# A change to a kernel

A Trainium2 kernel in raw Bass. Each change is traced through the code before it is run; then its result is given, and at the end why.

## The inputs

From the reference program:

~~~python
kernel_name = 'mk_xattn_ffn_d1_seqx_r4_c83f6c'
~~~

The reference program's inputs, by name, type and shape:

~~~text
x: float32 [8, 256, 256]
ctx_1024: float32 [8, 120, 256]
mask_BxS2_bf1: bool [8, 120]
L0_xattn_Wq: float32 [256, 256]
L0_xattn_bq: float32 [256]
L0_xattn_Wkv: float32 [256, 512]
L0_xattn_bkv: float32 [512]
L0_xattn_Wp: float32 [256, 256]
L0_xattn_bp: float32 [256]
L0_ffn_ln1_g: float32 [256]
L0_ffn_ln1_b: float32 [256]
L0_ffn_w1: float32 [1024, 256]
L0_ffn_b1: float32 [1024]
L0_ffn_ln2_g: float32 [1024]
L0_ffn_ln2_b: float32 [1024]
L0_ffn_w2: float32 [256, 1024]
L0_ffn_b2: float32 [256]
~~~

## The kernel

This version passes the check below. Parts that the changes do not touch are left out, as marked.

~~~python
from contextlib import ExitStack
import concourse.bass as bass
from concourse import mybir
ALU = mybir.AluOpType
ACT = mybir.ActivationFunctionType
F32 = mybir.dt.float32
BF16 = mybir.dt.bfloat16
F16 = mybir.dt.float16
I32 = mybir.dt.int32
U8 = mybir.dt.uint8
X = mybir.AxisListType.X
XY = mybir.AxisListType.XY
P = 128
LN_EPS = 1e-5
CLIP = 1e-5
ROUND = 1.5 * 2.0 ** 23
SHIFT = 1536.0
MASKED = 2.0 ** 126
RSQRT_MAGIC = 1597463007.0
def xattn_ffn(nc, x, ctxT, mask, maskT, Wq, bqT, Wkv, bkT, bv, Wp, bp, g1, b1n, w1T, b1, g2, b2n, w2T, b2, out):
    B, T, D = x.shape
    S = ctxT.shape[2]
    HID = w1T.shape[1]
    HD = 16
    H = D // HD
    NT = T // P
    NK = D // P
    NH = HID // P
    CH = 4
    NC = H // CH
    NM = NC * NT
    NG = H // 2
    HC = HID // 512
    PARTS = ((0, 0), (0, 1), (0, 2), (1, 0), (1, 1), (2, 0))
    R = len(PARTS)
    ROWS = 4
    PAIR = 2
    VW = 2 * HD
    QUAD = 4
    NQ = H // QUAD
    ctx = ExitStack()
    with ctx:
        sb = lambda name, shape, dt=F32: ctx.enter_context(nc.sbuf_tensor(name, shape, dt))
        ps = lambda name: ctx.enter_context(nc.psum_tensor(name, [P, 512], F32))
        sem = lambda name: ctx.enter_context(nc.semaphore(name))
# ... lines 46 to 48 left out
        wp = sb("wp", [P, NK, D])
        w1q = sb("w1q", [P, NK, HID], BF16)
        w2q = sb("w2q", [P, NH, D], F16)
        ones_h = sb("ones_h", [P, P], F16)
        shift_share = sb("shift_share", [P, P], F16)
        w2_total = sb("w2_total", [P, D], F16)
        wraw = sb("wraw", [P, 2, NK * HID])
        wtmp = sb("wtmp", [P, NK * HID])
        wsum = sb("wsum", [P, 2])
        wmean = sb("wmean", [P, 2])
# ... lines 59 to 68 left out
        b1n_row = sb("b1n_row", [P, D])
        g2_row = sb("g2_row", [P, HID])
        b2n_row = sb("b2n_row", [P, HID])
        b1_f = sb("b1_f", [1, 2, HID])
        b1_part = sb("b1_part", [1, 3, HID], BF16)
        b1s = sb("b1s", [R, HID], BF16)
        mask_row_u8 = sb("mask_row_u8", [P, B * S], U8)
        mask_col_u8 = sb("mask_col_u8", [S, B], U8)
        mask_row = sb("mask_row", [P, B * S], BF16)
        mask_col = sb("mask_col", [S, B])
        ident = sb("ident", [P, P])
        ident_bf = sb("ident_bf", [P, P], BF16)
        ident_h = sb("ident_h", [P, P], F16)
        ones = sb("ones", [P, P])
        ones_bf = sb("ones_bf", [P, P], BF16)
        x_raw = [sb(f"x_raw{p}", [P, NT, D]) for p in two]
        xb = [sb(f"xb{p}", [P, NT, D]) for p in two]
        cT = [sb(f"cT{p}", [P, NK, S]) for p in two]
        st1 = sb("st1", [P, NT, 6])
        mv1 = sb("mv1", [P, NT, 2])
        var1, rs1, tmp1 = (sb(name, [P, NT]) for name in ("var1", "rs1", "tmp1"))
        xn = sb("xn", [P, NT, D])
        xnT = sb("xnT", [P, NK, T])
        q_f = [sb(f"q_f{p}", [P, NK, T]) for p in two]
        kz = [sb(f"kz{p}", [P, NK, PAIR, S]) for p in two]
        m_row = [sb(f"m_row{p}", [P, CH, T], BF16) for p in two]
        vaug = [sb(f"vaug{p}", [S, H, VW]) for p in two]
        negm = sb("negm", [P, NT, H])
        m_part = sb("m_part", [P, NT, 2 * H], BF16)
        mT = sb("mT", [2 * H, T], BF16)
        pT = sb("pT", [S, H, T])
        rden = sb("rden", [P, NT, H])
        o_sb = sb("o_sb", [P, NT, D])
        o_raw = sb("o_raw", [P, NQ, T])
        oT = sb("oT", [P, NT, NK, P])
        x1 = [sb(f"x1_{p}", [P, NT, D]) for p in two]
        x1b = [sb(f"x1b{n}", [P, NT, D]) for n in range(3)]
        st2 = sb("st2", [P, NT, 6])
        mv2 = sb("mv2", [P, NT, 2])
        var2, rs2, tmp2 = (sb(name, [P, NT]) for name in ("var2", "rs2", "tmp2"))
        h1 = sb("h1", [P, NT, D])
        amax1, unit1, sc1, deq1, inv1, rest1 = (sb(name, [P, NT]) for name in
                                               ("amax1", "unit1", "sc1", "deq1", "inv1", "rest1"))
        s_part = sb("s_part", [P, NT, R], BF16)
        q1h = sb("q1h", [P, NT, D], F16)
        q1b = sb("q1b", [P, NT, NK, P], BF16)
        sTb = sb("sTb", [R, NT, P], BF16)
        u = sb("u", [P, NT, HID])
        usum = sb("usum", [P, NT, HC])
        negmu = sb("negmu", [P, NT])
        junk = sb("junk", [P, NT, HID], BF16)
        usq = sb("usq", [P, NT])
        var3, rs3, tmp3 = (sb(name, [P, NT]) for name in ("var3", "rs3", "tmp3"))
        hh = sb("hh", [P, NT, HID])
        amax2, unit2, sc2 = (sb(name, [P, NT]) for name in ("amax2", "unit2", "sc2"))
        deq2 = [sb(f"deq2_{p}", [P, NT]) for p in two]
        q2h = sb("q2h", [P, NT, HID], F16)
        q2T = sb("q2T", [P, NT, NH, P], F16)
        y = [sb(f"y{p}", [P, NT, D]) for p in two]
        sc = [ps(f"ps_sc{j}") for j in range(ROWS)]
        pg = [ps("pg0"), ps("pg1")]
        pa = ps("pa")
        pb = ps("pb")
        s_wproj = sem("s_wproj")
        s_attn_rows = sem("s_attn_rows")
        s_ffn_rows = sem("s_ffn_rows")
        s_wp_in = sem("s_wp_in")
# ... lines 136 to 149 left out
        s_c = [sem(f"s_c_p{p}") for p in two]
        s_stat1 = sem("s_stat1")
        s_rs1 = sem("s_rs1")
        s_xn = sem("s_xn")
        s_xb = sem("s_xb")
        s_xnT_ps = sem("s_xnT_ps")
# ... lines 156 to 177 left out
        s_x1 = [sem(f"s_x1_{t}") for t in two]
        s_stat2 = sem("s_stat2")
        s_rs2 = sem("s_rs2")
        s_centre = sem("s_centre")
        s_h1 = sem("s_h1")
        s_scale1 = sem("s_scale1")
        s_q1h = sem("s_q1h")
# ... lines 185 to 190 left out
        s_mu = [sem(f"s_mu{t}") for t in two]
        s_usq = [sem(f"s_usq{t}") for t in two]
        s_rs3 = sem("s_rs3")
        s_hz = [sem(f"s_hz{t}") for t in two]
        s_hh = [sem(f"s_hh{t}") for t in two]
        s_q2h = [sem(f"s_q2h{t}") for t in two]
        s_q2T = [sem(f"s_q2T{t}") for t in two]
# ... lines 198 to 202 left out
        def wait(eng, s, value):
            if value > 0:
                eng.wait_ge(s, value)
        def at(b, stage, *args):
            if 0 <= b < B:
                stage(b, *args)
        class Chain:
            def __init__(self, eng, s, per, b):
                self.eng, self.s, self.per, self.b, self.k = eng, s, per, b, 0
            def done(self):
                wait(self.eng, self.s, self.per * self.b + self.k)
            def count(self, ins):
                ins.then_inc(self.s, 1)
                self.k += 1
            def step(self, ins):
                self.count(ins)
                self.done()
            def end(self):
                assert self.k == self.per, (self.k, self.per)
        row = lambda r: r[:, :].rearrange("p (o d) -> p o d", o=1).to_broadcast([P, NT, D])
        NEWTON = 3
        STATS = 2 * NT + 3
        POOL_ROOT = 4 * NEWTON
        DVE_ROOT = 3 + 3 * NEWTON
        SCALE_PARTS = 4
        BIASES = 3
        SCALE1 = 5
        HIDDEN = 5
        CONSTANTS_BUILT = 10
        MASKS_BUILT = 12
        STEPS = range(B + 8)
        block = ctx.enter_context(nc.Block())
        @block.sync
        def _(sp):
            def load(b):
                n = b + 2
                if n >= B:
                    return
                p = n % 2
                wait(sp, s_xn, b + 1)
                wait(sp, s_xb, b + 1)
                sp.dma_start(x_raw[p][:, :, :], x[n].rearrange("(t p) d -> p t d", p=P)).then_inc(s_x[p], 16)
                wait(sp, s_kv_ps, b + 1)
                sp.dma_start(cT[p][:, :, :], ctxT[n].rearrange("(k p) s -> p k s", p=P)).then_inc(s_c[p], 16)
            def maximum_rows(b):
                p = b % 2
                sp.wait_ge(s_mT, b + 1)
                wait(sp, s_skey, NG * (b - 1))
                for j in range(ROWS):
                    sp.dma_start(m_row[p][32 * j:32 * j + 2, :, :], mT[2 * CH * j:2 * CH * (j + 1), :]
                                 ).then_inc(s_mrow[p], 16)
            def hidden_T(b, t):
                sp.wait_ge(s_q2h[t], b + 1)
                wait(sp, s_g2[t], b)
                sp.dma_start_transpose(q2T[:, t, :, :], q2h[:, t, :]).then_inc(s_q2T[t], 16)
            def store(b, t):
                sp.wait_ge(s_y[t], b + 1)
                sp.dma_start(out[b, t * P:(t + 1) * P, :], y[b % 2][:, t, :]).then_inc(s_out[b % 2][t], 16)
# ... lines 261 to 276 left out
            sp.dma_start(wp[:, :, :], Wp.rearrange("(k p) n -> p k n", p=P)).then_inc(s_wp_in, 16)
            for dst, src in ((g1_row, g1), (b1n_row, b1n), (b2_row, b2), (g2_row, g2), (b2n_row, b2n)):
                sp.dma_start(dst[:, :], spread(src, dst.shape[1])).then_inc(s_ffn_rows, 16)
            def b1_rows():
                sp.wait_ge(s_b1_part, 5)
                for r, (_, j) in enumerate(PARTS):
                    sp.dma_start(b1s[r:r + 1, :], b1_part[0:1, j, :]).then_inc(s_b1s, 16)
            def step(i):
                at(i - 6, hidden_T, 1)
                at(i - 6, hidden_T, 0)
                if i == 3:
                    b1_rows()
                at(i - 1, maximum_rows)
                at(i - 8, store, 0)
                at(i, load)
                at(i - 7, store, 1)
            for i in STEPS:
                step(i)
            for p in two:
                for t in two:
                    sp.wait_ge(s_out[p][t], 16 * (B // 2))
        @block.gpsimd
        def _(pool):
            built = 0
            def build(ins):
                nonlocal built
                built += 1
                ins.then_inc(s_const, 1)
                pool.wait_ge(s_const, built)
            build(nc.gpsimd.memset(ident[:, :], 0.0))
            build(nc.gpsimd.affine_select(out=ident[:, :], in_=ident[:, :], compare_op=ALU.not_equal, fill=1.0,
                                          base=0, pattern=[[-1, P]], channel_multiplier=1))
            build(nc.gpsimd.tensor_scalar(ident_bf[:, :], ident[:, :], 1.0, 0.0, ALU.mult, ALU.add))
            build(nc.gpsimd.tensor_scalar(ident_h[:, :], ident[:, :], 1.0, 0.0, ALU.mult, ALU.add))
            build(nc.gpsimd.memset(ones[:, :], 1.0))
            build(nc.gpsimd.memset(ones_bf[:, :], 1.0))
            build(nc.gpsimd.memset(ones_h[:, :], 1.0))
            build(nc.gpsimd.memset(shift_share[:, :], -SHIFT / P))
            for p in two:
                build(nc.gpsimd.memset(vaug[p][:, :, HD:VW], 1.0))
            assert built == CONSTANTS_BUILT
            def masks():
                pool.wait_ge(s_mask, 16 * 2)
                build(nc.gpsimd.tensor_scalar(mask_row[:, :], mask_row_u8[:, :], MASKED, -MASKED, ALU.mult, ALU.add))
                build(nc.gpsimd.tensor_scalar(mask_col[:, :], mask_col_u8[:, :], MASKED, -MASKED, ALU.mult, ALU.add))
                assert built == MASKS_BUILT
            def b1_parts():
                def part(k, ins):
                    ins.then_inc(s_b1_part, 1)
                    pool.wait_ge(s_b1_part, k)
                pool.wait_ge(s_b1, 16)
                part(1, nc.gpsimd.tensor_scalar(b1_part[:, 0, :], b1_f[:, 0, :], 1.0, 0.0, ALU.mult, ALU.add))
                part(2, nc.gpsimd.tensor_tensor(b1_f[:, 1, :], b1_f[:, 0, :], b1_part[:, 0, :], ALU.subtract))
                part(3, nc.gpsimd.tensor_scalar(b1_part[:, 1, :], b1_f[:, 1, :], 1.0, 0.0, ALU.mult, ALU.add))
                part(4, nc.gpsimd.tensor_tensor(b1_f[:, 0, :], b1_f[:, 1, :], b1_part[:, 1, :], ALU.subtract))
                part(5, nc.gpsimd.tensor_scalar(b1_part[:, 2, :], b1_f[:, 0, :], 1.0, 0.0, ALU.mult, ALU.add))
            def newton(b, s, v, r, tmp):
                c = Chain(pool, s, POOL_ROOT, b)
                for _ in range(NEWTON):
                    c.step(nc.gpsimd.tensor_tensor(tmp[:, :], r[:, :], r[:, :], ALU.mult))
                    c.step(nc.gpsimd.tensor_tensor(tmp[:, :], tmp[:, :], v[:, :], ALU.mult))
                    c.step(nc.gpsimd.tensor_scalar(tmp[:, :], tmp[:, :], -0.5, 1.5, ALU.mult, ALU.add))
                    c.step(nc.gpsimd.tensor_tensor(r[:, :], r[:, :], tmp[:, :], ALU.mult))
                c.end()
            def input_root(b):
                pool.wait_ge(s_stat1, STATS * (b + 1))
                newton(b, s_rs1, var1, rs1, tmp1)
            def residual_input(b):
                p = b % 2
                pool.wait_ge(s_attn_rows, 16 * 2)
                pool.wait_ge(s_x[p], 16 * (b // 2 + 1))
                for t in two:
                    wait(pool, s_x1[t], b - 1)
                nc.gpsimd.tensor_tensor(xb[p][:, :, :], x_raw[p][:, :, :], row(bp_row), ALU.add).then_inc(s_xb, 1)
            def maximum_parts(b, t):
                wait(pool, s_mT_ps, b)
                pool.wait_ge(s_max, NM * b + NC * (t + 1))
                c = Chain(pool, s_mpart[t], 2, b)
                whole = negm[:, t, :].rearrange("p (j c) -> p j c", c=CH)
                parts = m_part[:, t, :].rearrange("p (j r c) -> p j r c", r=2, c=CH)
                c.step(nc.gpsimd.tensor_scalar(parts[:, :, 0, :], whole, 1.0, 0.0, ALU.mult, ALU.add))
                c.count(nc.gpsimd.tensor_tensor(parts[:, :, 1, :], whole, parts[:, :, 0, :], ALU.subtract))
                c.end()
            def x1_root(b):
                pool.wait_ge(s_stat2, STATS * (b + 1))
                newton(b, s_rs2, var2, rs2, tmp2)
            def scale_parts(b):
                pool.wait_ge(s_scale1, SCALE1 * (b + 1))
                for t in two:
                    wait(pool, s_q1T[t], b)
                c = Chain(pool, s_spart, SCALE_PARTS, b)
                wide = lambda a, n: a.rearrange("p (t o) -> p t o", o=1).to_broadcast([P, NT, n])
                c.step(nc.gpsimd.tensor_scalar(s_part[:, :, 0:3], wide(inv1[:, :], 3), 1.0, 0.0, ALU.mult, ALU.add))
                c.step(nc.gpsimd.tensor_tensor(rest1[:, :], inv1[:, :], s_part[:, :, 0], ALU.subtract))
                c.step(nc.gpsimd.tensor_scalar(s_part[:, :, 3:5], wide(rest1[:, :], 2), 1.0, 0.0, ALU.mult, ALU.add))
                c.step(nc.gpsimd.tensor_tensor(s_part[:, :, 5], rest1[:, :], s_part[:, :, 3], ALU.subtract))
                c.end()
            def second_bias(b):
                pool.wait_ge(s_ffn_rows, 16 * 5)
                for t in two:
                    pool.wait_ge(s_x1[t], b + 1)
                    wait(pool, s_y[t], b - 2)
                nc.gpsimd.tensor_tensor(x1b[b % 3][:, :, :], x1[b % 2][:, :, :], row(b2_row), ALU.add
                                        ).then_inc(s_x1b, 1)
            def quantise_hidden(b, t):
                pool.wait_ge(s_hh[t], HIDDEN * (b + 1))
                wait(pool, s_q2T[t], 16 * b)
                nc.gpsimd.tensor_scalar(q2h[:, t, :], hh[:, t, :], sc2[:, t:t + 1], SHIFT, ALU.mult, ALU.add
                                        ).then_inc(s_q2h[t], 1)
            def step(i):
                at(i - 5, scale_parts)
                at(i - 7, quantise_hidden, 1)
                at(i - 7, quantise_hidden, 0)
                if i == 3:
                    b1_parts()
                at(i - 4, x1_root)
                at(i - 2, residual_input)
                at(i - 2, maximum_parts, 0)
                if i == 1:
                    masks()
                at(i - 5, second_bias)
                at(i - 2, maximum_parts, 1)
                at(i, input_root)
            for i in STEPS:
                step(i)
        @block.scalar
        def _(act):
            def normalised_T(b):
                act.wait_ge(s_xnT_ps, b + 1)
                wait(act, s_q_ps, b)
                nc.scalar.activation(xnT[:, :, :].rearrange("p k t -> p (k t)"), pa[:, :], ACT.Copy).then_inc(s_xnT, 1)
            def queries(b):
                act.wait_ge(s_bias, BIASES)
                act.wait_ge(s_q_ps, b + 1)
                wait(act, s_skey, NG * (b - 1))
                for m in range(NK):
                    nc.scalar.activation(q_f[b % 2][:, m, :], pa[:, m * T:(m + 1) * T], ACT.Identity,
                                         bias=bq_col[:, m:m + 1], scale=HD ** -0.5).then_inc(s_qf, 1)
            def keys(b):
                act.wait_ge(s_bias, BIASES)
                act.wait_ge(s_kv_ps, b + 1)
                wait(act, s_skey, NG * (b - 1))
                for m in range(NK):
                    for e in range(PAIR):
                        nc.scalar.activation(kz[b % 2][:, m, e, :], pb[:, m * S:(m + 1) * S], ACT.Identity,
                                             bias=bk_col[:, e, m:m + 1], scale=side[:, e:e + 1]).then_inc(s_kf, 1)
            def maxima_T(b):
                p = b % 2
                act.wait_ge(s_mT_ps, b + 1)
                wait(act, s_mrow[1 - p], 16 * ROWS * ((b + 1) // 2))
                nc.scalar.activation(mT[:, :], pb[0:2 * H, 0:T // 2].bitcast(BF16), ACT.Copy).then_inc(s_mT, 1)
            def exponential(b, g):
                act.wait_ge(s_skey, NG * b + g + 1)
                wait(act, s_pv, NQ * (b - 1) + g // 2 + 1)
                nc.scalar.activation(pT[:, 2 * g:2 * g + 2, :].rearrange("s h t -> s (h t)"), sc[g % ROWS][0:S, :],
                                     ACT.Exp, bias=mask_col[:, b:b + 1]).then_inc(s_exp, 1)
            def values_raw(b, half):
                act.wait_ge(s_pv, NQ * b + 2 * half + 2)
                for s in s_ovT:
                    wait(act, s, b)
                nc.scalar.activation(o_raw[:, 2 * half:2 * half + 2, :].rearrange("p q t -> p (q t)"), pa[:, :],
                                     ACT.Copy).then_inc(s_oraw, 1)
            def output_T(b, t):
                act.wait_ge(s_oT_ps[t], b + 1)
                wait(act, s_wp[t], b)
                nc.scalar.activation(oT[:, t].rearrange("p k t -> p (k t)"), pb[:, 0:NK * P], ACT.Copy
                                     ).then_inc(s_oT[t], 1)
            def first_quantise(b):
                act.wait_ge(s_scale1, SCALE1 * (b + 1))
                for s in s_q1T:
                    wait(act, s, b)
                for t in range(NT):
                    last = nc.scalar.activation(q1h[:, t, :], h1[:, t, :], ACT.Copy, scale=sc1[:, t:t + 1], bias=SHIFT)
                last.then_inc(s_q1h, 1)
            def first_T(b, t):
                act.wait_ge(s_q1T[t], b + 1)
                for c in range(HC):
                    wait(act, s_g1[c], NT * (b - 1) + t + 1)
                nc.scalar.activation(q1b[:, t].rearrange("p k t -> p (k t)"), pb[:, 0:P].bitcast(F16), ACT.Copy,
                                     bias=-SHIFT).then_inc(s_q1b[t], 1)
                nc.scalar.activation(sTb[:, t, :], pb[0:R, P:P + P // 2].bitcast(BF16), ACT.Copy
                                     ).then_inc(s_q1b[t], 1)
            def gelu(b, t, c):
                act.wait_ge(s_g1[c], NT * b + t + 1)
                wait(act, s_hz[t], b)
                wait(act, s_usq[t], b)
                nc.scalar.activation(u[:, t, c * 512:(c + 1) * 512], pg[c][:, :], ACT.Gelu,
                                     scale=deq1[:, t:t + 1], accum_out=usum[:, t, c:c + 1]).then_inc(s_gelu[c], 1)
            def squares(b, t):
                act.wait_ge(s_mu[t], b + 1)
                wait(act, s_rs3, DVE_ROOT * (b - 1) + 1)
                wait(act, s_usq[t], b)
                nc.scalar.activation(junk[:, t, :], u[:, t, :], ACT.Square, bias=negmu[:, t:t + 1],
                                     accum_out=usq[:, t:t + 1]).then_inc(s_usq[t], 1)
            def second_weight_totals():
                act.wait_ge(s_w2_sum, 1)
                nc.scalar.activation(w2_total[:, :], pb[:, 0:D], ACT.Copy).then_inc(s_w2_total, 1)
            def step(i):
                at(i - 2, exponential, 1)
                at(i - 2, exponential, 2)
                at(i - 2, exponential, 3)
                at(i - 1, keys)
                at(i - 2, exponential, 4)
                at(i - 2, exponential, 5)
                at(i - 2, exponential, 6)
                at(i - 2, exponential, 7)
                at(i - 2, values_raw, 0)
                at(i - 4, first_T, 0)
                at(i - 5, squares, 1)
                at(i - 2, values_raw, 1)
                at(i - 5, squares, 0)
                at(i - 4, first_T, 1)
                at(i - 2, output_T, 0)
                at(i - 4, gelu, 0, 1)
                at(i - 4, gelu, 0, 0)
                at(i - 1, maxima_T)
                at(i - 4, gelu, 1, 0)
                at(i - 2, output_T, 1)
                at(i, normalised_T)
                at(i - 4, gelu, 1, 1)
                at(i - 3, first_quantise)
                at(i, queries)
                if i == 3:
                    second_weight_totals()
                at(i - 1, exponential, 0)
            act.wait_ge(s_const, CONSTANTS_BUILT)
            act.wait_ge(s_wproj, 16 * 4)
            for i in STEPS:
                step(i)
        @block.tensor
        def _(pe):
            readers = {}
            def claim(bank, s, count):
                if bank in readers:
                    pe.wait_ge(*readers[bank])
                readers[bank] = (s, count)
            def transposes_x(b):
                pe.wait_ge(s_xn, b + 1)
                claim("pa", s_xnT, b + 1)
                for t in range(NT):
                    for k in range(NK):
                        last = nc.tensor.transpose(pa[:, k * T + t * P:k * T + (t + 1) * P],
                                                   xn[:, t, k * P:(k + 1) * P], ident[:, :])
                last.then_inc(s_xnT_ps, 1)
            def queries(b):
                claim("pa", s_qf, NK * (b + 1))
                for m in range(NK):
                    for k in range(NK):
                        last = nc.tensor.matmul(pa[:, m * T:(m + 1) * T], wq[:, k, m * P:(m + 1) * P],
                                                xnT[:, k, :], start=(k == 0), stop=(k == NK - 1))
                last.then_inc(s_q_ps, 1)
# ... lines 528 to 539 left out
            def token_scores(b, t):
                p = b % 2
                pe.wait_ge(s_qf, NK * (b + 1))
                pe.wait_ge(s_kf, NK * PAIR * (b + 1))
                pe.wait_ge(s_const, MASKS_BUILT)
                tok = slice(t * P, (t + 1) * P)
                for j in range(ROWS):
# ... lines 547 to 558 left out
            def transposes_max(b):
                for t in range(NT):
                    pe.wait_ge(s_mpart[t], 2 * (b + 1))
                claim("pb", s_mT, b + 1)
                for t in range(NT):
                    last = nc.tensor.transpose(pb[0:2 * H, t * P // 2:(t + 1) * P // 2].bitcast(BF16),
                                               m_part[:, t, :], ident_bf[:, :])
                last.then_inc(s_mT_ps, 1)
# ... lines 567 to 592 left out
            def transposes_values(b, t):
                pe.wait_ge(s_oraw, 2 * (b + 1))
                claim("pa", s_o[t], b + 1)
                for q in range(NQ):
                    last = nc.tensor.transpose(pa[:, q * P:(q + 1) * P], o_raw[:, q, t * P:(t + 1) * P], ident[:, :])
                last.then_inc(s_ovT[t], 1)
            def transposes_out(b, t):
                pe.wait_ge(s_o[t], b + 1)
                claim("pb", s_x1[t], b + 1)
                for k in range(NK):
                    last = nc.tensor.transpose(pb[:, k * P:(k + 1) * P], o_sb[:, t, k * P:(k + 1) * P], ident[:, :])
                last.then_inc(s_oT_ps[t], 1)
            def project(b, t):
                pe.wait_ge(s_wp_in, 16)
                pe.wait_ge(s_oT[t], b + 1)
                for k in range(NK):
                    last = nc.tensor.matmul(pb[:, 256:256 + D], oT[:, t, k, :], wp[:, k, :],
                                            start=(k == 0), stop=(k == NK - 1))
                last.then_inc(s_wp[t], 1)
            def transposes_first(b, t):
                pe.wait_ge(s_q1h, b + 1)
                pe.wait_ge(s_spart, SCALE_PARTS * (b + 1))
                claim("pb", s_q1b[t], 2 * (b + 1))
                for k in range(NK):
                    nc.tensor.transpose(pb[:, k * P // 2:(k + 1) * P // 2].bitcast(F16), q1h[:, t, k * P:(k + 1) * P],
                                        ident_h[:, :])
                nc.tensor.transpose(pb[0:R, P:P + P // 2].bitcast(BF16), s_part[:, t, :],
                                    ident_bf[:, :]).then_inc(s_q1T[t], 1)
            def first_product(b, t, c):
                pe.wait_ge(s_wqt, 1)
                pe.wait_ge(s_b1s, 16 * R)
                pe.wait_ge(s_q1b[t], 2 * (b + 1))
                claim(f"pg{c}", s_gelu[c], NT * b + t + 1)
                cols = slice(c * 512, (c + 1) * 512)
                for k in range(NK):
                    nc.tensor.matmul(pg[c][:, :], q1b[:, t, k, :], w1q[:, k, cols], start=(k == 0), stop=False)
                nc.tensor.matmul(pg[c][:, :], sTb[:, t, :], b1s[:, cols], start=False, stop=True).then_inc(s_g1[c], 1)
            def second_weight_sums():
                pe.wait_ge(s_wqt, 2)
                claim("pb", s_w2_total, 1)
                for k in range(NH):
                    last = nc.tensor.matmul(pb[:, 0:D], ones_h[:, :], w2q[:, k, :], start=(k == 0), stop=(k == NH - 1))
                last.then_inc(s_w2_sum, 1)
            def second_product(b, t):
                pe.wait_ge(s_w2_total, 1)
                pe.wait_ge(s_q2T[t], 16 * (b + 1))
                claim(f"pg{t}", s_y[t], b + 1)
                for k in range(NH):
                    nc.tensor.matmul(pg[t][:, 0:D], q2T[:, t, k, :], w2q[:, k, :], start=(k == 0), stop=False)
                nc.tensor.matmul(pg[t][:, 0:D], shift_share[:, :], w2_total[:, :], start=False, stop=True
                                 ).then_inc(s_g2[t], 1)
            def weight_totals():
                pe.wait_ge(s_wabs, 2)
                claim("pb", s_wscale, 1)
                nc.tensor.matmul(pb[:, 0:2], ones[:, :], wsum[:, :], start=True, stop=True).then_inc(s_wtot, 1)
            def step(i):
                at(i - 2, transposes_out, 1)
                at(i, transposes_x)
                if i == 1:
                    weight_totals()
                at(i - 2, project, 1)
                at(i, queries)
                if i == 3:
                    second_weight_sums()
                at(i - 1, key_scores, 0)
                at(i - 6, second_product, 1)
                at(i, keys_values)
                at(i - 1, key_scores, 1)
                at(i - 1, values, 0)
                at(i - 6, second_product, 0)
                at(i - 1, values, 1)
                at(i - 3, transposes_first, 0)
                at(i, token_scores, 0)
                at(i - 1, values, 2)
                at(i - 3, transposes_first, 1)
                at(i - 1, values, 3)
                at(i - 3, first_product, 0, 1)
                at(i - 1, transposes_values, 0)
                at(i, token_scores, 1)
                at(i - 1, transposes_out, 0)
                at(i - 3, first_product, 0, 0)
                at(i - 1, project, 0)
                at(i - 1, transposes_values, 1)
                at(i - 3, first_product, 1, 0)
                at(i, transposes_max)
                at(i - 3, first_product, 1, 1)
            pe.wait_ge(s_const, CONSTANTS_BUILT)
            pe.wait_ge(s_wproj, 16 * 4)
            for i in STEPS:
                step(i)
        @block.vector
        def _(dve):
            def statistics(b, src, st, mv, v, r, tmp, s, mul, add):
                c = Chain(dve, s, STATS, b)
                for t in range(NT):
                    c.count(nc.vector.bn_stats(st[:, t, :], src[:, t, :]))
                for t in range(NT):
                    wait(dve, s, STATS * b + t + 1)
                    c.count(nc.vector.bn_aggr(mv[:, t, :], st[:, t, :]))
                c.done()
                c.step(nc.vector.tensor_scalar(v[:, :], mv[:, :, 1], mul, add, ALU.mult, ALU.add))
                for k in range(2):
                    if k:
                        c.done()
                    c.count(guess(k, v, r, tmp))
                c.end()
            def guess(k, v, r, tmp):
                if k == 0:
                    return nc.vector.tensor_scalar(tmp[:, :].bitcast(I32), v[:, :].bitcast(I32), 1, None,
                                                   ALU.logical_shift_right)
                return nc.vector.tensor_scalar(r[:, :].bitcast(I32), tmp[:, :].bitcast(I32), -1.0, RSQRT_MAGIC,
                                               ALU.mult, ALU.add)
            def input_statistics(b):
                dve.wait_ge(s_x[b % 2], 16 * (b // 2 + 1))
                wait(dve, s_rs1, POOL_ROOT * b)
                statistics(b, x_raw[b % 2], st1, mv1, var1, rs1, tmp1, s_stat1, 1.0, LN_EPS)
            def normalise(b):
                dve.wait_ge(s_rs1, POOL_ROOT * (b + 1))
                wait(dve, s_xnT_ps, b)
                for t in range(NT):
                    last = nc.vector.tensor_scalar(xn[:, t, :], x_raw[b % 2][:, t, :], mv1[:, t, 0:1], rs1[:, t:t + 1],
                                                   ALU.subtract, ALU.mult)
                last.then_inc(s_xn, 1)
            def values_bias(b):
                dve.wait_ge(s_attn_rows, 16 * 2)
                dve.wait_ge(s_kv_ps, b + 1)
                dve.wait_ge(s_kf, NK * PAIR * (b + 1))
                wait(dve, s_pv, NQ * (b - 1))
                nc.vector.tensor_tensor(vaug[b % 2][:, :, 0:HD],
                                        pb[0:S, 256:256 + D].rearrange("s (h d) -> s h d", h=H),
                                        bv_row[0:S, :].rearrange("s (h d) -> s h d", h=H), ALU.add).then_inc(s_v, 1)
            def maximum(b, n):
                t, j = divmod(n, ROWS)
                if j == 0:
                    wait(dve, s_mpart[t], 2 * b)
                dve.wait_ge(s_stok, NM * b + n + 1)
                nc.vector.tensor_reduce(negm[:, t, j * CH:(j + 1) * CH],
                                        sc[j][:, 0:CH * S].rearrange("p (h s) -> p h s", h=CH), X, ALU.max,
                                        negate=True).then_inc(s_max, 1)
            def attention_output(b, t):
                dve.wait_ge(s_ovT[t], b + 1)
                wait(dve, s_oT_ps[t], b)
                acc = pa[:, 0:H * VW].rearrange("p (h v) -> p h v", h=H)
                nc.vector.reciprocal(rden[:, t, :], acc[:, :, HD]).then_inc(s_rden[t], 1)
                dve.wait_ge(s_rden[t], b + 1)
                nc.vector.tensor_tensor(o_sb[:, t, :].rearrange("p (h d) -> p h d", h=H), acc[:, :, 0:HD],
                                        rden[:, t, :].rearrange("p (h o) -> p h o", o=1).to_broadcast([P, H, HD]),
                                        ALU.mult).then_inc(s_o[t], 1)
            def first_residual(b, t):
                dve.wait_ge(s_wp[t], b + 1)
                dve.wait_ge(s_xb, b + 1)
                wait(dve, s_x1b, b - 1)
                nc.vector.tensor_tensor(x1[b % 2][:, t, :], pb[:, 256:256 + D], xb[b % 2][:, t, :], ALU.add
                                        ).then_inc(s_x1[t], 1)
            def x1_statistics(b):
                for t in two:
                    dve.wait_ge(s_x1[t], b + 1)
                wait(dve, s_rs2, POOL_ROOT * b)
                statistics(b, x1[b % 2], st2, mv2, var2, rs2, tmp2, s_stat2, 1.0 + LN_EPS, LN_EPS * LN_EPS)
            def centre(b):
                wait(dve, s_q1h, b)
                dve.wait_ge(s_ffn_rows, 16 * 5)
                dve.wait_ge(s_stat2, STATS * (b + 1))
                for t in range(NT):
                    last = nc.vector.scalar_tensor_tensor(h1[:, t, :], x1[b % 2][:, t, :], mv2[:, t, 0:1],
                                                          g1_row[:, :], ALU.subtract, ALU.mult)
                last.then_inc(s_centre, 1)
            def first_normalise(b):
                dve.wait_ge(s_centre, b + 1)
                dve.wait_ge(s_rs2, POOL_ROOT * (b + 1))
                for t in range(NT):
                    last = nc.vector.scalar_tensor_tensor(h1[:, t, :], h1[:, t, :], rs2[:, t:t + 1], b1n_row[:, :],
                                                          ALU.mult, ALU.add)
                last.then_inc(s_h1, 1)
            def first_scale(b):
                dve.wait_ge(s_wscale, 2)
                dve.wait_ge(s_h1, b + 1)
                c = Chain(dve, s_scale1, SCALE1, b)
                c.step(nc.vector.tensor_reduce(amax1[:, :], h1[:, :, :], X, ALU.max, apply_absolute_value=True))
                c.step(nc.vector.tensor_scalar(unit1[:, :], amax1[:, :], CLIP, 1.0 / 127.0, ALU.max, ALU.mult))
                wait(dve, s_q1h, b)
                c.step(nc.vector.reciprocal(sc1[:, :], unit1[:, :]))
                for s in s_gelu:
                    wait(dve, s, NT * b)
                c.count(nc.vector.tensor_scalar(deq1[:, :], unit1[:, :], wmean[:, 0:1], None, ALU.mult))
                wait(dve, s_spart, SCALE_PARTS * b)
                c.count(nc.vector.tensor_scalar(inv1[:, :], sc1[:, :], wscale[:, 0:1], None, ALU.mult))
                c.end()
            def hidden_mean(b, t):
                for s in s_gelu:
                    dve.wait_ge(s, NT * b + t + 1)
                wait(dve, s_usq[t], b)
                nc.vector.tensor_scalar(negmu[:, t:t + 1], usum[:, t, 0:1], usum[:, t, 1:2], -1.0 / HID,
                                        ALU.add, ALU.mult).then_inc(s_mu[t], 1)
            def hidden_centre(b, t):
                dve.wait_ge(s_mu[t], b + 1)
                wait(dve, s_q2h[t], b)
                nc.vector.scalar_tensor_tensor(hh[:, t, :], u[:, t, :], negmu[:, t:t + 1], g2_row[:, :],
                                               ALU.add, ALU.mult).then_inc(s_hz[t], 1)
            def hidden_root(b):
                for s in s_usq:
                    dve.wait_ge(s, b + 1)
                c = Chain(dve, s_rs3, DVE_ROOT, b)
                c.step(nc.vector.tensor_scalar(var3[:, :], usq[:, :], 1.0 / HID, LN_EPS, ALU.mult, ALU.add))
                for k in range(2):
                    c.step(guess(k, var3, rs3, tmp3))
                for _ in range(NEWTON):
                    c.step(nc.vector.scalar_tensor_tensor(tmp3[:, :], rs3[:, :], -0.5, var3[:, :], ALU.mult, ALU.mult))
                    c.step(nc.vector.tensor_tensor(tmp3[:, :], tmp3[:, :], rs3[:, :], ALU.mult))
                    c.step(nc.vector.scalar_tensor_tensor(rs3[:, :], tmp3[:, :], 1.5, rs3[:, :], ALU.add, ALU.mult))
                c.end()
            def hidden_normalise(b, t):
                dve.wait_ge(s_rs3, DVE_ROOT * (b + 1))
                dve.wait_ge(s_hz[t], b + 1)
                nc.vector.scalar_tensor_tensor(hh[:, t, :], hh[:, t, :], rs3[:, t:t + 1], b2n_row[:, :],
                                               ALU.mult, ALU.add).then_inc(s_hh[t], 1)
            def hidden_scale(b, t):
                col = slice(t, t + 1)
                c = Chain(dve, s_hh[t], HIDDEN, b)
                c.k = 1
                c.done()
                c.step(nc.vector.tensor_reduce(amax2[:, col], hh[:, t, :], X, ALU.max, apply_absolute_value=True))
                c.step(nc.vector.tensor_scalar(unit2[:, col], amax2[:, col], CLIP, 1.0 / 127.0, ALU.max, ALU.mult))
                wait(dve, s_q2h[t], b)
                c.count(nc.vector.reciprocal(sc2[:, col], unit2[:, col]))
                c.count(nc.vector.tensor_scalar(deq2[b % 2][:, col], unit2[:, col], wmean[:, 1:2], None, ALU.mult))
                c.end()
            def second_residual(b, t):
                dve.wait_ge(s_hh[t], HIDDEN * (b + 1))
                dve.wait_ge(s_g2[t], b + 1)
                dve.wait_ge(s_x1b, b + 1)
                wait(dve, s_out[b % 2][t], 16 * (b // 2))
                nc.vector.scalar_tensor_tensor(y[b % 2][:, t, :], pg[t][:, 0:D], deq2[b % 2][:, t:t + 1],
                                               x1b[b % 3][:, t, :], ALU.mult, ALU.add).then_inc(s_y[t], 1)
            def weight_sums(n):
                dve.wait_ge(s_wraw[n], 16)
                nc.vector.tensor_reduce(wsum[:, n:n + 1], wraw[:, n, :], X, ALU.add,
                                        apply_absolute_value=True).then_inc(s_wabs, 1)
            def weight_scales():
                def link(k, ins):
                    ins.then_inc(s_wscale, 1)
                    dve.wait_ge(s_wscale, k)
                dve.wait_ge(s_wtot, 1)
                link(1, nc.vector.tensor_scalar(wmean[:, :], pb[:, 0:2], 1.0 / (D * HID), CLIP, ALU.mult, ALU.max))
                link(2, nc.vector.reciprocal(wscale[:, :], wmean[:, :]))
            def ternary_weights(n):
# ... lines 839 to 842 left out
                dve.wait_ge(s_wtern, 2 * n + 1)
                nc.vector.tensor_scalar(wtmp[:, :], wtmp[:, :], -1.0, ROUND, ALU.max, ALU.add).then_inc(s_wtern, 1)
                dve.wait_ge(s_wtern, 2 * n + 2)
                nc.vector.tensor_scalar(dst[:, :, :].rearrange("p k n -> p (k n)"), wtmp[:, :], -ROUND, None,
                                        ALU.add).then_inc(s_wqt, 1)
            def attention_biases():
                dve.wait_ge(s_const, CONSTANTS_BUILT)
                nc.vector.tensor_reduce(side[:, :], ident[:, :].rearrange("p (a e i) -> p e a i", a=ROWS, e=PAIR),
                                        XY, ALU.add).then_inc(s_side, 1)
                dve.wait_ge(s_side, 1)
                dve.wait_ge(s_wproj, 16 * 4)
                nc.vector.tensor_scalar(bq_col[:, :], bq_raw[:, :], HD ** -0.5, None, ALU.mult).then_inc(s_bias, 1)
                for e in range(PAIR):
                    nc.vector.tensor_scalar(bk_col[:, e, :], bk_raw[:, :], side[:, e:e + 1], None, ALU.mult
                                            ).then_inc(s_bias, 1)
            def step(i):
                at(i - 4, first_normalise)
                at(i, input_statistics)
                if i == 2:
                    weight_scales()
                at(i - 6, hidden_normalise, 1)
                at(i - 4, first_scale)
                if i == 2:
                    ternary_weights(0)
                at(i - 6, hidden_normalise, 0)
                at(i - 3, first_residual, 1)
                at(i - 6, hidden_scale, 1)
                at(i - 6, hidden_scale, 0)
                if i == 1:
                    weight_sums(1)
                at(i - 3, x1_statistics)
                at(i - 5, hidden_mean, 0)
                at(i - 5, hidden_mean, 1)
                at(i, normalise)
                at(i - 7, second_residual, 1)
                at(i - 3, centre)
                at(i - 1, values_bias)
                at(i - 7, second_residual, 0)
                at(i - 5, hidden_centre, 0)
                if i == 0:
                    attention_biases()
                    weight_sums(0)
                at(i - 1, maximum, 0)
                at(i - 5, hidden_centre, 1)
                at(i - 1, maximum, 1)
                at(i - 1, maximum, 2)
                at(i - 1, maximum, 3)
                at(i - 2, attention_output, 0)
                at(i - 1, maximum, 4)
                at(i - 1, maximum, 5)
                at(i - 1, maximum, 6)
                at(i - 5, hidden_root)
                at(i - 1, maximum, 7)
                at(i - 2, first_residual, 0)
                at(i - 2, attention_output, 1)
                if i == 2:
                    ternary_weights(1)
            for i in STEPS:
                step(i)
def kernel(**inputs):
    import numpy as _np
    import concourse.bacc as _bacc
    from concourse import mybir as _mybir
    from concourse.bass_utils import run_bass_kernel_spmd as _run
    mask = _np.asarray(inputs["mask_BxS2_bf1"]).view(_np.uint8)
    bq, bkv = _np.asarray(inputs["L0_xattn_bq"]), _np.asarray(inputs["L0_xattn_bkv"])
# ... lines 909 to 922 left out
    for name, value in laid_out.items():
        a = _np.ascontiguousarray(value)
        arrays[f"in_{name}"] = a
        args.append(nc.dram_tensor(f"in_{name}", a.shape, _mybir.dt.from_np(a.dtype), kind="ExternalInput").ap())
    out = nc.dram_tensor("out_0", arrays["in_x"].shape, _mybir.dt.float32, kind="ExternalOutput").ap()
    xattn_ffn(nc, *args, out)
    r = _run(nc, [arrays], core_ids=[0])
    return r.results[0]["out_0"]
~~~

## The check

Each version is built for the chip and then run in the instruction-level simulator with its race detector on. The run must end, and the outputs must be finite and agree with the reference within bounds. A version can fail by a data race, a semaphore race, a deadlock, NaN or inf, wrong values, a read of memory that it has not written, or a refusal by the build. The simulator fills memory that was never written with NaN and refuses most reads of bytes that still belong to an earlier tile.

## Change 1, to the kernel above

~~~diff
--- before.py
+++ after.py
@@ -6,7 +6,6 @@
 F32 = mybir.dt.float32
 BF16 = mybir.dt.bfloat16
 F16 = mybir.dt.float16
-I32 = mybir.dt.int32
 U8 = mybir.dt.uint8
 X = mybir.AxisListType.X
 XY = mybir.AxisListType.XY
@@ -16,7 +15,6 @@
 ROUND = 1.5 * 2.0 ** 23
 SHIFT = 1536.0
 MASKED = 2.0 ** 126
-RSQRT_MAGIC = 1597463007.0
 def xattn_ffn(nc, x, ctxT, mask, maskT, Wq, bqT, Wkv, bkT, bv, Wp, bp, g1, b1n, w1T, b1, g2, b2n, w2T, b2, out):
     B, T, D = x.shape
     S = ctxT.shape[2]
@@ -86,7 +84,8 @@
         cT = [sb(f"cT{p}", [P, NK, S]) for p in two]
         st1 = sb("st1", [P, NT, 6])
         mv1 = sb("mv1", [P, NT, 2])
-        var1, rs1, tmp1 = (sb(name, [P, NT]) for name in ("var1", "rs1", "tmp1"))
+        var1, rs1 = (sb(name, [P, NT]) for name in ("var1", "rs1"))
+        minus_half = sb("minus_half", [P, NT])
         xn = sb("xn", [P, NT, D])
         xnT = sb("xnT", [P, NK, T])
         q_f = [sb(f"q_f{p}", [P, NK, T]) for p in two]
@@ -105,7 +104,7 @@
         x1b = [sb(f"x1b{n}", [P, NT, D]) for n in range(3)]
         st2 = sb("st2", [P, NT, 6])
         mv2 = sb("mv2", [P, NT, 2])
-        var2, rs2, tmp2 = (sb(name, [P, NT]) for name in ("var2", "rs2", "tmp2"))
+        var2, rs2 = (sb(name, [P, NT]) for name in ("var2", "rs2"))
         h1 = sb("h1", [P, NT, D])
         amax1, unit1, sc1, deq1, inv1, rest1 = (sb(name, [P, NT]) for name in
                                                ("amax1", "unit1", "sc1", "deq1", "inv1", "rest1"))
@@ -118,7 +117,7 @@
         negmu = sb("negmu", [P, NT])
         junk = sb("junk", [P, NT, HID], BF16)
         usq = sb("usq", [P, NT])
-        var3, rs3, tmp3 = (sb(name, [P, NT]) for name in ("var3", "rs3", "tmp3"))
+        var3, rs3 = (sb(name, [P, NT]) for name in ("var3", "rs3"))
         hh = sb("hh", [P, NT, HID])
         amax2, unit2, sc2 = (sb(name, [P, NT]) for name in ("amax2", "unit2", "sc2"))
         deq2 = [sb(f"deq2_{p}", [P, NT]) for p in two]
@@ -220,16 +219,14 @@
             def end(self):
                 assert self.k == self.per, (self.k, self.per)
         row = lambda r: r[:, :].rearrange("p (o d) -> p o d", o=1).to_broadcast([P, NT, D])
-        NEWTON = 3
-        STATS = 2 * NT + 3
-        POOL_ROOT = 4 * NEWTON
-        DVE_ROOT = 3 + 3 * NEWTON
+        STATS = 2 * NT
+        ROOT = 2
         SCALE_PARTS = 4
         BIASES = 3
         SCALE1 = 5
         HIDDEN = 5
-        CONSTANTS_BUILT = 10
-        MASKS_BUILT = 12
+        CONSTANTS_BUILT = 11
+        MASKS_BUILT = 13
         STEPS = range(B + 8)
         block = ctx.enter_context(nc.Block())
         @block.sync
@@ -309,6 +306,7 @@
             build(nc.gpsimd.tensor_scalar(ident_bf[:, :], ident[:, :], 1.0, 0.0, ALU.mult, ALU.add))
             build(nc.gpsimd.tensor_scalar(ident_h[:, :], ident[:, :], 1.0, 0.0, ALU.mult, ALU.add))
             build(nc.gpsimd.memset(ones[:, :], 1.0))
+            build(nc.gpsimd.memset(minus_half[:, :], -0.5))
             build(nc.gpsimd.memset(ones_bf[:, :], 1.0))
             build(nc.gpsimd.memset(ones_h[:, :], 1.0))
             build(nc.gpsimd.memset(shift_share[:, :], -SHIFT / P))
@@ -330,17 +328,15 @@
                 part(3, nc.gpsimd.tensor_scalar(b1_part[:, 1, :], b1_f[:, 1, :], 1.0, 0.0, ALU.mult, ALU.add))
                 part(4, nc.gpsimd.tensor_tensor(b1_f[:, 0, :], b1_f[:, 1, :], b1_part[:, 1, :], ALU.subtract))
                 part(5, nc.gpsimd.tensor_scalar(b1_part[:, 2, :], b1_f[:, 0, :], 1.0, 0.0, ALU.mult, ALU.add))
-            def newton(b, s, v, r, tmp):
-                c = Chain(pool, s, POOL_ROOT, b)
-                for _ in range(NEWTON):
-                    c.step(nc.gpsimd.tensor_tensor(tmp[:, :], r[:, :], r[:, :], ALU.mult))
-                    c.step(nc.gpsimd.tensor_tensor(tmp[:, :], tmp[:, :], v[:, :], ALU.mult))
-                    c.step(nc.gpsimd.tensor_scalar(tmp[:, :], tmp[:, :], -0.5, 1.5, ALU.mult, ALU.add))
-                    c.step(nc.gpsimd.tensor_tensor(r[:, :], r[:, :], tmp[:, :], ALU.mult))
+            def root(b, s, raw, v, r, mul, add):
+                c = Chain(pool, s, ROOT, b)
+                c.step(nc.gpsimd.tensor_scalar(v[:, :], raw, mul, add, ALU.mult, ALU.add))
+                c.count(nc.gpsimd.tensor_tensor(r[:, :], v[:, :], minus_half[:, :], ALU.pow))
                 c.end()
             def input_root(b):
                 pool.wait_ge(s_stat1, STATS * (b + 1))
-                newton(b, s_rs1, var1, rs1, tmp1)
+                wait(pool, s_xn, b)
+                root(b, s_rs1, mv1[:, :, 1], var1, rs1, 1.0, LN_EPS)
             def residual_input(b):
                 p = b % 2
                 pool.wait_ge(s_attn_rows, 16 * 2)
@@ -359,7 +355,14 @@
                 c.end()
             def x1_root(b):
                 pool.wait_ge(s_stat2, STATS * (b + 1))
-                newton(b, s_rs2, var2, rs2, tmp2)
+                wait(pool, s_h1, b)
+                root(b, s_rs2, mv2[:, :, 1], var2, rs2, 1.0 + LN_EPS, LN_EPS * LN_EPS)
+            def hidden_root(b):
+                for s in s_usq:
+                    pool.wait_ge(s, b + 1)
+                for s in s_hh:
+                    wait(pool, s, HIDDEN * (b - 1) + 1)
+                root(b, s_rs3, usq[:, :], var3, rs3, 1.0 / HID, LN_EPS)
             def scale_parts(b):
                 pool.wait_ge(s_scale1, SCALE1 * (b + 1))
                 for t in two:
@@ -396,6 +399,7 @@
                     masks()
                 at(i - 5, second_bias)
                 at(i - 2, maximum_parts, 1)
+                at(i - 5, hidden_root)
                 at(i, input_root)
             for i in STEPS:
                 step(i)
@@ -464,7 +468,7 @@
                                      scale=deq1[:, t:t + 1], accum_out=usum[:, t, c:c + 1]).then_inc(s_gelu[c], 1)
             def squares(b, t):
                 act.wait_ge(s_mu[t], b + 1)
-                wait(act, s_rs3, DVE_ROOT * (b - 1) + 1)
+                wait(act, s_rs3, ROOT * (b - 1) + 1)
                 wait(act, s_usq[t], b)
                 nc.scalar.activation(junk[:, t, :], u[:, t, :], ACT.Square, bias=negmu[:, t:t + 1],
                                      accum_out=usq[:, t:t + 1]).then_inc(s_usq[t], 1)
@@ -682,32 +686,20 @@
                 step(i)
         @block.vector
         def _(dve):
-            def statistics(b, src, st, mv, v, r, tmp, s, mul, add):
+            def statistics(b, src, st, mv, s):
                 c = Chain(dve, s, STATS, b)
                 for t in range(NT):
                     c.count(nc.vector.bn_stats(st[:, t, :], src[:, t, :]))
                 for t in range(NT):
                     wait(dve, s, STATS * b + t + 1)
                     c.count(nc.vector.bn_aggr(mv[:, t, :], st[:, t, :]))
-                c.done()
-                c.step(nc.vector.tensor_scalar(v[:, :], mv[:, :, 1], mul, add, ALU.mult, ALU.add))
-                for k in range(2):
-                    if k:
-                        c.done()
-                    c.count(guess(k, v, r, tmp))
                 c.end()
-            def guess(k, v, r, tmp):
-                if k == 0:
-                    return nc.vector.tensor_scalar(tmp[:, :].bitcast(I32), v[:, :].bitcast(I32), 1, None,
-                                                   ALU.logical_shift_right)
-                return nc.vector.tensor_scalar(r[:, :].bitcast(I32), tmp[:, :].bitcast(I32), -1.0, RSQRT_MAGIC,
-                                               ALU.mult, ALU.add)
             def input_statistics(b):
                 dve.wait_ge(s_x[b % 2], 16 * (b // 2 + 1))
-                wait(dve, s_rs1, POOL_ROOT * b)
-                statistics(b, x_raw[b % 2], st1, mv1, var1, rs1, tmp1, s_stat1, 1.0, LN_EPS)
+                wait(dve, s_rs1, ROOT * b)
+                statistics(b, x_raw[b % 2], st1, mv1, s_stat1)
             def normalise(b):
-                dve.wait_ge(s_rs1, POOL_ROOT * (b + 1))
+                dve.wait_ge(s_rs1, ROOT * (b + 1))
                 wait(dve, s_xnT_ps, b)
                 for t in range(NT):
                     last = nc.vector.tensor_scalar(xn[:, t, :], x_raw[b % 2][:, t, :], mv1[:, t, 0:1], rs1[:, t:t + 1],
@@ -747,8 +739,8 @@
             def x1_statistics(b):
                 for t in two:
                     dve.wait_ge(s_x1[t], b + 1)
-                wait(dve, s_rs2, POOL_ROOT * b)
-                statistics(b, x1[b % 2], st2, mv2, var2, rs2, tmp2, s_stat2, 1.0 + LN_EPS, LN_EPS * LN_EPS)
+                wait(dve, s_rs2, ROOT * b)
+                statistics(b, x1[b % 2], st2, mv2, s_stat2)
             def centre(b):
                 wait(dve, s_q1h, b)
                 dve.wait_ge(s_ffn_rows, 16 * 5)
@@ -759,7 +751,7 @@
                 last.then_inc(s_centre, 1)
             def first_normalise(b):
                 dve.wait_ge(s_centre, b + 1)
-                dve.wait_ge(s_rs2, POOL_ROOT * (b + 1))
+                dve.wait_ge(s_rs2, ROOT * (b + 1))
                 for t in range(NT):
                     last = nc.vector.scalar_tensor_tensor(h1[:, t, :], h1[:, t, :], rs2[:, t:t + 1], b1n_row[:, :],
                                                           ALU.mult, ALU.add)
@@ -789,20 +781,8 @@
                 wait(dve, s_q2h[t], b)
                 nc.vector.scalar_tensor_tensor(hh[:, t, :], u[:, t, :], negmu[:, t:t + 1], g2_row[:, :],
                                                ALU.add, ALU.mult).then_inc(s_hz[t], 1)
-            def hidden_root(b):
-                for s in s_usq:
-                    dve.wait_ge(s, b + 1)
-                c = Chain(dve, s_rs3, DVE_ROOT, b)
-                c.step(nc.vector.tensor_scalar(var3[:, :], usq[:, :], 1.0 / HID, LN_EPS, ALU.mult, ALU.add))
-                for k in range(2):
-                    c.step(guess(k, var3, rs3, tmp3))
-                for _ in range(NEWTON):
-                    c.step(nc.vector.scalar_tensor_tensor(tmp3[:, :], rs3[:, :], -0.5, var3[:, :], ALU.mult, ALU.mult))
-                    c.step(nc.vector.tensor_tensor(tmp3[:, :], tmp3[:, :], rs3[:, :], ALU.mult))
-                    c.step(nc.vector.scalar_tensor_tensor(rs3[:, :], tmp3[:, :], 1.5, rs3[:, :], ALU.add, ALU.mult))
-                c.end()
             def hidden_normalise(b, t):
-                dve.wait_ge(s_rs3, DVE_ROOT * (b + 1))
+                dve.wait_ge(s_rs3, ROOT * (b + 1))
                 dve.wait_ge(s_hz[t], b + 1)
                 nc.vector.scalar_tensor_tensor(hh[:, t, :], hh[:, t, :], rs3[:, t:t + 1], b2n_row[:, :],
                                                ALU.mult, ALU.add).then_inc(s_hh[t], 1)
@@ -891,7 +871,6 @@
                 at(i - 1, maximum, 4)
                 at(i - 1, maximum, 5)
                 at(i - 1, maximum, 6)
-                at(i - 5, hidden_root)
                 at(i - 1, maximum, 7)
                 at(i - 2, first_residual, 0)
                 at(i - 2, attention_output, 1)
~~~

### Trace

**Step 1. The diff, in its order.**
- `I32` and `RSQRT_MAGIC` go.
- `tmp1`, `tmp2`, `tmp3` go; `minus_half` [P, NT] float32 is new.
- `STATS` goes from 2*NT+3 to 2*NT. `POOL_ROOT` and `DVE_ROOT` are replaced by `ROOT = 2`. `CONSTANTS_BUILT` becomes 11 and `MASKS_BUILT` 13.
- gpsimd adds a memset of `minus_half`.
- `newton` becomes `root`: one `tensor_scalar` into v, one `tensor_tensor` with `ALU.pow` into r.
- `input_root` and `x1_root` gain waits on `s_xn` and `s_h1`, and read `mv1[:, :, 1]` and `mv2[:, :, 1]`.
- `hidden_root` moves from vector to gpsimd, waits on `s_usq` and `s_hh`, and increments `s_rs3`. It stands in the gpsimd step at `i - 5`, between `maximum_parts, 1` and `input_root`.
- scalar `squares` waits for `ROOT * (b - 1) + 1`.
- vector `statistics` loses the variance and the guess; vector's waits on `s_rs1`, `s_rs2` and `s_rs3` use `ROOT`.

**Step 2. Constants.** NT = 2, since `two` and NT are used alike, so `STATS` is 4. The builds are ident, affine_select, ident_bf, ident_h, ones, minus_half, ones_bf, ones_h and shift_share, nine, plus two vaug: 11. Two masks make 13. Both asserts hold. Each build is followed by `pool.wait_ge(s_const, built)`, so `minus_half` has landed before any pow on that engine.

**Step 3. Operands.** All root operands are float32 in SBUF, [128, 2]; none is in PSUM, which GpSimd cannot reach. `mv1[:, :, 1]` has an 8-byte step and is element-aligned. The Trainium skill does not say whether GpSimd accepts pow in `tensor_tensor`. That stays open and is no finding by itself.

**Step 4. Can `s_rs1` be met by the wrong increment?** At b = 0 the tensor_scalar gives 1 and `c.step` waits for 1, then pow gives 2. At b = 1 the wait is for 3, which needs the old 2 plus the new one. A middle b waits for 2b+1, and the last b for 2(B-1)+1. `normalise(b)` waits for 2(b+1), reached only after pow. Counts agree.

**Step 5. Does `root(b)` overwrite `rs1` or `var1` early?** `wait(pool, s_xn, b)` needs `normalise(b-1)`, which itself waited for `s_rs1` >= 2b. Both the old reader of `rs1` and the old pow reading `var1` are therefore done. `mv1` is rewritten by `input_statistics(b+1)` only after `wait(dve, s_rs1, ROOT * b)` with b+1, that is 2(b+1). Closed. For the second root, `wait(pool, s_h1, b)` and `wait(dve, s_rs2, ROOT * b)` do the same.

**Step 6. Do the shortened statistics still order the aggregate?** At b = 0, bn_stats give 1 and 2, and the aggregates wait for 1 and 2 and end at 4. At b = 1 the counts run 5 to 8 and the waits are for 5 and 6. gpsimd waits for `STATS * (b + 1)`, 4 then 8, so both aggregates have landed. The removed DVE waits guarded only the removed variance and guess.

**Step 7. Memory of `hidden_root` on gpsimd.** It waits for both `s_usq` >= b+1, so `usq` has been written. At b = 0 `HIDDEN * (b - 1) + 1` is -4 and is skipped. At b = 1 it is 1, the increment of `hidden_normalise(0, t)`, the last reader of `rs3`. `squares(b+1)` waits for 2b+1, the count of the tensor_scalar that read `usq`. No data race shows here.

**Step 8. Can gpsimd afford to block there?** The engines' step numbers differ in what they deliver, so the positions need following. gpsimd is one in-order stream, and a blocked wait holds everything after it. In gpsimd step 5:
- `at(i - 5, scale_parts)` is batch 0, leaving `s_spart` = 4;
- `x1_root(1)`, `residual_input(3)` and `maximum_parts(3, ·)` follow, where those batches exist;
- `at(i - 5, hidden_root)` is batch 0 and waits for `s_usq[0]` and `s_usq[1]` >= 1.

`scale_parts(1)` comes only in gpsimd step 6, behind that wait.

**Step 9. Who raises `s_usq`?** Only scalar `squares`. `at(i - 5, squares, 1)` for batch 0 is in scalar step 5. The same step has `at(i - 4, first_T, 0)` before it, which is batch 1. Its first line is `act.wait_ge(s_q1T[t], b + 1)`, so `s_q1T[0]` >= 2.

**Step 10. Who raises `s_q1T[0]` to 2?** `transposes_first(1, 0)` on tensor, at `i - 3`, in tensor step 4. It waits `pe.wait_ge(s_spart, SCALE_PARTS * (b + 1))`, which is 8. `s_spart` is 4 after `scale_parts(0)`; 8 needs all four instructions of `scale_parts(1)`. No other printed line increments `s_spart`.

**Step 11. The loop closes.** gpsimd at `hidden_root(0)` waits for `squares(0, 0)` and `squares(0, 1)`. Scalar must first pass `first_T(1, 0)`. That waits for tensor at `transposes_first(1, 0)`, which waits for `scale_parts(1)`. That instruction sits in gpsimd step 6, after `hidden_root(0)`. Can one link be satisfied early? `s_usq` starts at 0 and batch 0 is its first use. Neither wait is skipped through a non-positive value. All four streams are fixed program order, so timing does not help.

**Step 12. Does batch 1 exist?** The double buffers and the final wait `16 * (B // 2)` for both parities imply B is at least 2 and even. With B = 2, `scale_parts(1)` and `first_T(1, 0)` both exist and the cycle remains.

**Step 13. Was it present before?** `hidden_root(0)` stood late in vector step 5. gpsimd passed from step 5 to step 6 with no `s_usq` wait. Its `input_root(5)`, where present, waited only for `input_statistics(5)`, early in vector step 5. `scale_parts(1)` needs `first_scale(1)`, also early in vector step 5, before the old `hidden_root(0)`. So the old order let `s_spart` reach 8, and the move creates the cycle.

**Step 14. The remaining new waits.** `input_root(i)` on `s_xn` >= i needs `normalise(i-1)` in vector step i-1, which needs only gpsimd step i-1. `x1_root(i-4)` needs `first_normalise(i-5)` in vector step i-1. These add no cycle. `key_scores`, `values` and `keys_values` are partly left out, but unseen waits there could only add blocking; the seen cycle needs none of them.

**Step 15. Weighing.** The counts and buffer reuse hold. Pow on GpSimd is an open legality question and would be met at the build if refused. The cycle through `s_usq`, `s_q1T[0]` and `s_spart` is certain on every schedule. The forecast is that the run stops with gpsimd in `hidden_root(0)`, scalar in `first_T(1, 0)` and tensor in `transposes_first(1, 0)`.

Verdict before the run: it deadlocks (chance of passing: 3 in 100).

### Result

The version deadlocked.

~~~text
DeadlockException: Deadlock detected!
simulate(): machine quiescent with 5 timeline(s) still parked — deadlock:
  Core 0: PL waits for ACT, ACT waits for PE, PE waits for PL.
  Core 0: PL is stuck at I-381 (EventSemaphore, just before kernel.py:333): s_usq0 (Sem177) is 0 and must be >= 1. ACT I-949 (Activation, kernel.py:473) would add 1, but comes 6 instructions after I-939, where ACT is stuck; 7 more instructions would add to it.
  Core 0: ACT is stuck at I-939 (EventSemaphore, just before kernel.py:459): s_q1T0 (Sem167) is 1 and must be >= 2. PE I-2050 (Matmult, kernel.py:623) would add 1, but comes 3 instructions after I-2047, where PE is stuck; 6 more instructions would add to it.
  Core 0: PE is stuck at I-2047 (EventSemaphore, just before kernel.py:621): s_spart (Sem166) is 4 and must be >= 8. PL I-393 (TensorScalarPtr, kernel.py:372) would add 1, but comes 7 instructions after I-381, where PL is stuck; 27 more instructions would add to it.
  Core 0: DVE is stuck at I-3430 (EventSemaphore, just before kernel.py:705): s_rs1 (Sem123) is 10 and must be >= 12. PL I-387 (TensorScalarPtr, kernel.py:333) would add 1, but comes 4 instructions after I-381, where PL is stuck; 5 more instructions would add to it.
  Core 0: SP is stuck at I-124 (DMACopy, kernel.py:241): s_xb (Sem125) is 4 and must be >= 5. PL I-410 (TensorTensor, kernel.py:346) would add 1, but comes 16 instructions after I-381, where PL is stuck; 3 more instructions would add to it.
~~~

## Trying a fix

Steps 8 to 11 found this fault: PL waits for s_usq0 in hidden_root(0), ACT for s_q1T0 >= 2, and PE for s_spart >= 8. A repair must let scale_parts(1) precede hidden_root(0) on gpsimd, yet finish the root before vector step 6 blocks gpsimd's later work.

~~~diff
--- before.py
+++ after.py
@@ -400,5 +400,5 @@
                 at(i - 5, second_bias)
                 at(i - 2, maximum_parts, 1)
-                at(i - 5, hidden_root)
+                at(i - 6, hidden_root)
                 at(i, input_root)
             for i in STEPS:
~~~

scale_parts(i - 5) now precedes hidden_root(i - 6), so tensor and scalar can reach its squares. Vector's hidden_normalise(i - 6) needs a root from gpsimd's same step, and the work before that root needs only vector step i - 1 or earlier. Counts and reuse waits keep their batch arithmetic. The pow in input_root already ran, since s_rs1 stands at 10. Left-out waits and numerical agreement remain the risks, both small. Chance of passing: 91 in 100.

The patched version passed the check.

The run confirms that moving the call to `i - 6` removes the cycle; it passed in the simulator, though the patched version was not run on a chip. The patch cures the fault and gives up nothing of the change: the root stays on gpsimd, with pow. It gives up only the earlier place of `hidden_root` in gpsimd's order, one step sooner. The try's words that a repair "must let scale_parts(1) precede hidden_root(0)" say too much: each link of the cycle is a candidate. Scalar's order is another place to look, since both `squares` calls for batch 0 stand behind `first_T(1, 0)` there. Placing them ahead of it would take out that link. This was not run, and it would need its own check of the waits, left-out lines included.

## Why change 1 failed

A wait must not stand ahead, in its own in-order stream, of an instruction that its fulfilment needs. The rule follows from the printed step lists and the message. Before the change, `hidden_root` stood on vector behind `first_scale` of the next batch, and gpsimd had no wait on `s_usq`. No timing lets the order escape, so a chip would hang too (not run).

The trace in hindsight. The forecast was right, and steps 8 to 11 decided it.

Step 14 is false where it says that `normalise(i-1)` "needs only gpsimd step i-1": it also has `wait(dve, s_xnT_ps, b)`, an increment from tensor's `transposes_x(i-2)`, and earlier vector work stands in front of it. Its conclusion that these waits add no cycle fits the patched version, which keeps them and passes.

Step 11 speaks of "All four streams", but the cycle it describes runs through three: gpsimd, scalar and tensor. Its conclusion stands.

Step 3 left pow on GpSimd open. The failing version reached the simulator and the patched version keeps pow and passes, so the build takes it. Step 12's case of B = 2 was not run; `s_rs1` at 10 shows five batches through `input_root`.

To carry over. When a block that waits on another engine moves to a different in-order stream, follow its wait back through each engine's step order and check that no link needs an instruction placed later in the new stream, here the next batch's `scale_parts`.
